# A change to a kernel

A Trainium2 kernel in raw Bass. Each change is traced through the code before it is run; then its result is given, and at the end why.

## The inputs

From the reference program:

~~~python
kernel_name = 'mk_audio_tower_d2_tok_audfeat256_r4_098c61'
~~~

The reference program's inputs, by name, type and shape:

~~~text
x: float32 [32, 375, 64]
L0_tok_w: float32 [5, 1, 64]
L0_tok_b: float32 [64]
L0_tok_gamma: float32 [64]
L0_tok_beta: float32 [64]
L0_tok_alpha: float32 [64]
L0_attn_Wq: float32 [64, 256]
L0_attn_Wk: float32 [64, 256]
L0_attn_Wv: float32 [64, 256]
L0_attn_Wo: float32 [256, 64]
L0_attn_bo: float32 [64]
L0_ffn_hl_w: float32 [4, 16, 64]
L0_ffn_hl_b: float32 [4, 16]
L0_ffn_wq: float32 [4, 4, 16, 16]
L0_ffn_wk: float32 [4, 16, 16]
L0_ffn_wv: float32 [4, 16, 16]
L0_ffn_gate_w: float32 [4, 4, 64]
L0_ffn_gate_b: float32 [4, 4]
L0_ffn_ln_g: float32 [16]
L0_ffn_ln_b: float32 [16]
L0_ffn_fc1_w: float32 [16, 16]
L0_ffn_fc1_b: float32 [16]
L0_ffn_fc2_w: float32 [16, 16]
L0_ffn_fc2_b: float32 [16]
L0_ffn_fnorm_g: float32 [16]
L0_ffn_fnorm_b: float32 [16]
L0_ffn_fgate_w: float32 [4, 64]
L1_attn_Wqkv: float32 [192, 64]
L1_attn_bqkv: float32 [192]
L1_attn_Wproj: float32 [64, 64]
L1_attn_bproj: float32 [64]
L1_attn_temperature: float32 [1, 8, 1, 1]
L1_ffn_gamma: float32 [64]
L1_ffn_beta: float32 [64]
L1_ffn_Wr: float32 [64, 8]
L1_ffn_br: float32 [8]
L1_ffn_W1: float32 [8, 64, 128]
L1_ffn_b1: float32 [8, 128]
L1_ffn_W2: float32 [8, 128, 64]
L1_ffn_b2: float32 [8, 64]
~~~

## The kernel

This version passes the check below. Parts that the changes do not touch are left out, as marked.

~~~python
from contextlib import ExitStack
import numpy as np
import concourse.bass as bass
from concourse import mybir
F32 = mybir.dt.float32
BF16 = mybir.dt.bfloat16
U32 = mybir.dt.uint32
ALU = mybir.AluOpType
ACT = mybir.ActivationFunctionType
AX = mybir.AxisListType
B, T_IN, C = 32, 375, 64
TAPS, STRIDE = 5, 2
N = (T_IN + STRIDE - 1) // STRIDE
PAD = ((N - 1) * STRIDE + TAPS - T_IN) // 2
P = N // 2
HALVES = 2
TILES = B * HALVES
# ... lines 18 to 21 left out
NH, NE, D = 4, 4, 16
TH, TD = 8, 8
E, HID = 8, 128
# ... lines 25 to 28 left out
WEIGHTS = {}
def _place(name, cols):
    start = WEIGHTS["_"] if "_" in WEIGHTS else 0
    WEIGHTS[name] = (start, cols)
    WEIGHTS["_"] = start + cols
for _name, _cols in [
    ("conv", TAPS * C), ("conv_b", C), ("tok_gamma", C), ("tok_beta", C), ("tok_alpha", C),
    ("wq", 256), ("wk", 256), ("wv", 256), ("wo", 2 * C), ("bo", C),
    ("hl_t", 128), ("hl_bt", 1), ("hl", C), ("hl_b", C), ("ewq", NE * 128), ("ewk", 128), ("ewv", C),
# ... lines 38 to 44 stand in the diff
W_COLS = WEIGHTS.pop("_")
def build(nc, x_pad, weights, out, stages=5, only=False, h_in=None):
    with ExitStack() as ctx:
        def sb(name, shape, dt=F32):
            return ctx.enter_context(nc.sbuf_tensor(name, shape, dt))
        stream = sb("stream", [P, TILES, C])
        wsb = sb("wsb", [128, W_COLS])
        ident = sb("ident", [128, 128])
        identb = sb("identb", [P, P], BF16)
# ... lines 54 to 64 stand in the diff
            (alibi_attention, expert_attention, taylor_attention, mixture)[stages - 2](env)
            write_out(env, out)
            return
        if stages >= 2:
            alibi_attention(env)
        if stages >= 3:
            expert_attention(env)
        if stages >= 4:
            taylor_attention(env)
        if stages >= 5:
            mixture(env)
        write_out(env, out)
def clear_semaphores(nc, sems):
    with nc.Block() as block:
        @block.sync
        def _(sp):
# ... lines 81 to 87 stand in the diff
    CHUNKS = B // CH
    COUNT = float(N * C)
    WIN = TAPS * C
    with ExitStack() as ctx:
        def sb(name, shape, dt=F32):
            return ctx.enter_context(nc.sbuf_tensor(name, shape, dt))
        sems = []
        def sem(name):
            sems.append(ctx.enter_context(nc.semaphore(name)))
            return sems[-1]
        window = [sb(f"window{i}", [P, CT, WIN]) for i in range(2)]
        prod = [sb(f"prod{i}", [P, CT, C]) for i in range(TAPS)]
        square = sb("tok_square", [P, CT, C])
# ... lines 101 to 106 stand in the diff
        window_in = [sem("window_in0"), sem("window_in1")]
        window_used = sem("window_used")
        const_set = sem("const_set")
# ... lines 110 to 116 stand in the diff
        block = ctx.enter_context(nc.Block())
        def windows(c, h):
            row = (T_IN + 2 * PAD) * C
            return bass.AP(tensor=x_pad.tensor, offset=c * CH * row + h * P * STRIDE * C,
                           ap=[[STRIDE * C, P], [row, CH], [1, WIN]])
        @block.sync
        def _(sp):
            sp.dma_start(wsb[:], weights).then_inc(weights_in, 16)
# ... lines 125 to 130 left out
        def _(pool):
            nc.gpsimd.memset(ones[:], 1.0).then_inc(const_set, 1)
            nc.gpsimd.memset(neg_half[:], -0.5).then_inc(const_set, 1)
            nc.gpsimd.memset(ident[:], 0.0).then_inc(const_set, 1)
            nc.gpsimd.memset(identb[:], 0.0).then_inc(const_set, 1)
            pool.wait_ge(const_set, 4)
# ... lines 137 to 145 stand in the diff
            for c in range(2 * CHUNKS):
                pe.wait_ge(sums_ready, c + 1)
                nc.tensor.matmul(ps[0:P, 0:CT], ones[:, 0:P], sums[:], start=True, stop=True)\
                    .then_inc(totals_ready, 1)
        @block.vector
        def _(dve):
# ... lines 152 to 162 left out
            dve.wait_ge(weights_in, 16)
            for c in range(CHUNKS):
                y = stream[:, c * CT:(c + 1) * CT, :]
# ... lines 166 to 187 left out
                link(nc.vector.tensor_tensor(rows(y), rows(y), by_row(mean), ALU.subtract))
# ... lines 189 to 205 left out
        self.eng, self.sem, self.base, self.n = eng, sem, 0, 0
# ... lines 207 to 220 left out
def need(eng, sem, value):
    if not (isinstance(value, int) and value <= 0):
        eng.wait_ge(sem, value)
# ... lines 224 to 234 left out
def alibi_attention(env):
    nc, stream, w = env["nc"], env["stream"], env["w"]
    ident, identb, ones, neg_half = env["ident"], env["identb"], env["ones"], env["neg_half"]
    U = HEADS // QUAD
    SLOPES = [0.5 ** (h + 1) for h in range(HEADS)]
    with ExitStack() as ctx:
        def sb(name, shape, dt=F32):
            return ctx.enter_context(nc.sbuf_tensor("al_" + name, shape, dt))
        def psum(name, shape, dt=F32):
            return ctx.enter_context(nc.psum_tensor("al_" + name, shape, dt))
        def sem(name):
            return ctx.enter_context(nc.semaphore("al_" + name))
# ... lines 247 to 256 left out
        xT = sb("xT", [C, N])
# ... lines 258 to 267 left out
        S = psum("S", [128, 3, 512])
        PT = psum("PT", [128, 3, 512])
        O = psum("O", [128, 512])
        X = psum("X", [128, 512])
# ... lines 272 to 281 left out
        block = ctx.enter_context(nc.Block())
        def fill(b, what):
            if isinstance(b, int) and b == 0:
                return {"xT": 4, "k": 5, "q": 6, "v": 7}[what]
            if isinstance(b, int) and b == B - 1:
                return 8 + 5 * (b - 1) + {"out": 0, "tail": 1}[what]
            return b * 5 + 3 + {"xT": 0, "k": 1, "q": 2, "out": 3, "v": 4}[what]
        @block.tensor
        def _(pe):
            def fill_X(n, matmuls):
                need(pe, misc_free, n)
                for k, (dst, a, m, kw) in enumerate(matmuls):
                    last = nc.tensor.matmul(dst, a, m, **kw)
                last.then_inc(misc_full, 1)
            def transposed_x(n, row):
                pe.wait_ge(xn_ready, row + 1)
                fill_X(n, [(X[0:C, h * P:(h + 1) * P], xn[:, h, :], ident[0:P, 0:P], dict(start=True, stop=True))
                           for h in range(HALVES)])
            def project_qk(n, name):
                need(pe, misc_free, n)
                for g in range(U):
                    last = nc.tensor.matmul(X[:, g * N:(g + 1) * N], w(name, C)[:, g * 128:(g + 1) * 128], xT[:],
                                            start=True, stop=True)
                last.then_inc(misc_full, 1)
            def project_v(n):
                need(pe, misc_free, n)
                for h in range(HALVES):
                    last = nc.tensor.matmul(X[0:P, h * 256:(h + 1) * 256], xT[:, h * P:(h + 1) * P], w("wv", C),
                                            start=True, stop=True)
                last.then_inc(misc_full, 1)
            def scores(b, par, g):
# ... lines 313 to 315 left out
                for k in range(3):
# ... lines 317 to 323 left out
                    nc.tensor.matmul(S[0:P, k, 0:2 * N], identb[:], bias, start=False, stop=True).then_inc(s_full, 1)
            def transpose_probs(b, par, g):
# ... lines 326 to 330 left out
                for k in range(3):
                    for j in (range(2 * k, 2 * k + 2) if k < 2 else range(QUAD)):
                        lo = p[:, 1 + j // 2, (j % 2) * N:(j % 2) * N + P]
                        hi = p[:, 1 + j // 2, (j % 2) * N + P:(j % 2) * N + N]
                        if k < 2:
                            nc.tensor.transpose(PT[0:P, k, (j % 2) * N:(j % 2) * N + P], p[:, 0, j * P:(j + 1) * P],
                                                ident[0:P, 0:P])
                            last = nc.tensor.transpose(PT[0:P, k, (j % 2) * N + P:(j % 2) * N + N], lo, ident[0:P, 0:P])
                        else:
                            last = nc.tensor.transpose(PT[0:P, 2, j * P:(j + 1) * P], hi, ident[0:P, 0:P])
# ... lines 341 to 369 left out
            def body(b, par, first, last):
                scores(b, par, 1)
                if not last:
                    transposed_x(fill(b, "xT"), b + 1)
# ... lines 374 to 376 left out
                if not last:
                    pe.wait_ge(misc_free, fill(b, "xT") + 1)
# ... lines 379 to 401 left out
        def _(act):
            def copy_out(n, dst, rows, cols, scale=1.0):
                act.wait_ge(misc_full, n + 1)
                nc.scalar.activation(dst, X[0:rows, 0:cols], ACT.Copy, scale=scale).then_inc(misc_free, 1)
            def flat(t):
                return t.rearrange("p a b -> p (a b)")
            def exps(b, g):
                u = b * U + g
                p = prob[g % 2]
                for k in range(3):
                    act.wait_ge(max_done, 3 * u + k + 1)
                    for j in (range(QUAD) if k == 0 else range(2 * k - 2, 2 * k)):
                        cols = slice(j * P, (j + 1) * P) if k == 0 else slice((j % 2) * N, (j % 2) * N + N)
# ... lines 415 to 418 left out
            def copy_probs(b, g):
                act.wait_ge(pt_full, 3 * (b * U + g) + 1)
                nc.scalar.activation(probT[g % 2][:, 0, :], PT[0:P, 0, 0:2 * N], ACT.Copy).then_inc(pt_act, 1)
            def keys(n, b):
                need(act, kpad_ready, b)
                act.wait_ge(misc_full, n + 1)
                nc.scalar.activation(flat(kT[:]), X[:, 0:U * N], ACT.Copy).then_inc(misc_free, 1)
                act.wait_ge(misc_free, n + 1)
                act.sem_inc(kT_ready, 1)
            def body(b, par, first, last):
                exps(b, 1)
                if not last:
                    copy_out(fill(b, "xT"), xT[:], C, N)
# ... lines 432 to 439 left out
            copy_out(0, xT[:], C, N)
# ... lines 441 to 446 left out
        def _(pool):
# ... lines 448 to 469 left out
            def rstds(b):
# ... lines 471 to 473 left out
                nc.gpsimd.tensor_tensor(rstd[:], variance[:], neg_half[:, 0:HALVES], ALU.pow).then_inc(rstd_ready, 1)
# ... lines 475 to 488 left out
        def _(dve):
            steps = Steps(dve, dve_step)
            PER_ROW = 8
            def statistics(b):
                for h in range(HALVES):
                    steps.mark(nc.vector.bn_stats(stats[:, h, :], stream[:, b * HALVES + h, :]))
                steps.settle()
                dve.sem_inc(stats_settled, 1)
# ... lines 497 to 499 left out
            def normalise(b):
                dve.wait_ge(stats_ready, b + 1)
                dve.wait_ge(rstd_ready, b + 1)
                for h in range(HALVES):
                    last = nc.vector.tensor_scalar(xn[:, h, :], stream[:, b * HALVES + h, :], moments[:, h, 0:1],
                                                   rstd[:, h:h + 1], ALU.subtract, ALU.mult)
# ... lines 506 to 520 left out
            def divide(b, g):
# ... lines 522 to 524 left out
                dve.sem_inc(o_free, 1)
                dve.sem_inc(onT_ready, 1)
            def add_out(n, b):
# ... lines 528 to 531 left out
                dve.sem_inc(misc_free, 1)
                y = stream[:, bass.ds(b * HALVES, HALVES), :]
# ... lines 534 to 555 left out
def expert_attention(env):
    nc, stream, w = env["nc"], env["stream"], env["w"]
    ident, identb, neg_half = env["ident"], env["identb"], env["neg_half"]
    residual = env["residual"]
    residual_rows(env, residual)
# ... lines 561 to 563 left out
    with ExitStack() as ctx:
        def sb(name, shape, dt=F32):
            return ctx.enter_context(nc.sbuf_tensor("ex_" + name, shape, dt))
        def two(name, shape, dt=F32):
            return [sb(f"{name}{i}", shape, dt) for i in range(2)]
        def psum(name, shape):
            return ctx.enter_context(nc.psum_tensor("ex_" + name, shape, F32))
# ... lines 571 to 582 left out
        xT = sb("xT", [C, N])
# ... lines 584 to 598 left out
        top = sb("top", [P, HALVES * NH])
# ... lines 600 to 614 left out
        R = psum("R", [128, 3, 512])
        T = psum("T", [128, 3, 512])
        O = psum("O", [128, 512])
        X = psum("X", [128, 512])
        names = """consts stats_set settled aggregate stats_ready var_set rstd_ready xn_ready kT_ready kpad_ready xT_full xT_used
            sx_full sx_used k_full q01_full q01_used q23_full q23_used v_full v_used m_full m_used pickA_full
            pickA_used pickB_full pickB_used fxT_full fxT_used fc1_full fc1_used fc2_full fc2_used r_full r_used
            t_full t_used causal_done o_full o_used gate_ready gexp_ready gs_ready mixed_ready v8_ready r8_ready
            fx_ready h1m_ready v9_ready r9_ready fout_ready fprod_ready fgate_ready fexp_ready dve_step""".split()
        sem = {n: ctx.enter_context(nc.semaphore("ex_" + n)) for n in names}
        CONSTS = 17
        DEPTH = 6
        block = ctx.enter_context(nc.Block())
        def valid(r):
            return not isinstance(r, int) or 0 <= r < B
        def row_halves(r):
            return stream[:, bass.ds(r * HALVES, HALVES), :]
# ... lines 632 to 636 left out
        FILLS = [("xT", FRONT), ("m1", UNIT), ("sx", FRONT), ("m2", UNIT), ("pickA", TAIL), ("fc2", FIN),
                 ("k", FRONT), ("m3", UNIT), ("q01", FRONT), ("pickB", TAIL), ("fxT", MLP),
                 ("q23", FRONT), ("m0", FRONT), ("v", FRONT), ("fc1", MLP)]
        USES = {"xT": "xT_used", "sx": "sx_used", "pickA": "pickA_used", "fc2": "fc2_used", "k": "kT_ready",
# ... lines 641 to 643 left out
        def use_before(t, name):
            i = [n for n, _ in FILLS].index(name) - 1
# ... lines 646 to 659 left out
        def _(pool):
# ... lines 661 to 689 left out
            def body(t, par):
                u = (par + 0) % 2
                for e in range(NE):
# ... lines 693 to 700 left out
                    if valid(r):
                        p = pT[e % 2]
                        pool.wait_ge(sem["t_used"], 3 * (r * NE + e) + 3)
                        pool.sem_inc(sem["settled"], 1)
# ... lines 705 to 716 left out
                    if e == 0 and valid(r):
                        pool.wait_ge(sem["v8_ready"], r + 1)
                        nc.gpsimd.tensor_tensor(r8[:], v8[:], neg_half[:, 0:8], ALU.pow).then_inc(sem["r8_ready"], 1)
                    r = t - FIN
                    if e == 2 and valid(r):
                        pool.wait_ge(sem["v9_ready"], r + 1)
                        nc.gpsimd.tensor_tensor(r9[:], v9[:], neg_half[:, 0:8], ALU.pow).then_inc(sem["r9_ready"], 1)
# ... lines 724 to 739 left out
        def _(pe):
# ... lines 741 to 855 left out
        def _(act):
            def used(name, dst, rows, cols, func=ACT.Copy, **kw):
                nc.scalar.activation(dst, X[rows, cols], func, **kw).then_inc(sem[name], 1)
            def body(t, par):
# ... lines 860 to 862 left out
                for e in range(NE):
                    if valid(rf):
                        if e == 0:
                            act.wait_ge(sem["xT_full"], rf + 1)
# ... lines 867 to 899 left out
                    if e == 2 and valid(rt):
                        act.wait_ge(sem["gate_ready"], rt + 1)
# ... lines 902 to 908 left out
                    if e == 3 and valid(rm):
                        act.wait_ge(sem["fc1_full"], rm + 1)
                        used("fc1_used", h1T[:], slice(0, C), slice(0, N), ACT.Relu, bias=w("fc1_b", C))
# ... lines 912 to 914 left out
        def _(dve):
# ... lines 916 to 925 left out
            def scale_shift(dst, z, r, gamma, beta, ready):
                link(tt(heads(z), heads(z), r[:].unsqueeze(2).broadcast_to([P, HALVES * NH, D]), ALU.mult))
                link(tt(z[:], z[:], over_halves(gamma), ALU.mult))
                tt(dst[:], z[:], over_halves(beta), ALU.add).then_inc(sem[ready], 1)
            def body(t, par):
                rf, ru, rt, rm, rn, rl = t - FRONT, t - UNIT, t - TAIL, t - MLP, t - FIN, t - LAST
                odd = 1 - par
                for e in range(NE):
# ... lines 934 to 948 left out
                    if e == 0 and valid(rl):
                        dve.wait_ge(sem["fprod_ready"], HALVES * (rl + 1))
                        link(red(fgate[:], fprod[:], AX.X, ALU.add))
                        link(red(top[:, 0:HALVES], fgate[:], AX.X, ALU.max))
                        tt(fgate[:], fgate[:], top[:, 0:HALVES].unsqueeze(2).broadcast_to([P, HALVES, NH]), ALU.subtract)\
                            .then_inc(sem["fgate_ready"], 1)
                    if e == 0 and valid(rm):
# ... lines 956 to 959 left out
                        link(tt(cent[:], cent[:], residual[:], ALU.add))
                        centre(cent, v8, "v8_ready")
                    if e == 1 and valid(rl):
                        dve.wait_ge(sem["fexp_ready"], rl + 1)
                        link(red(top[:, 0:HALVES], fexp[:], AX.X, ALU.add))
                        link(nc.vector.reciprocal(top[:, 0:HALVES], top[:, 0:HALVES]))
                        link(tt(fexp[:], fexp[:], top[:, 0:HALVES].unsqueeze(2).broadcast_to([P, HALVES, NH]), ALU.mult))
# ... lines 967 to 974 left out
                    if e == 3 and valid(rt):
                        dve.wait_ge(sem["gexp_ready"], rt + 1)
                        flat = gate_exp[:].rearrange("p h n e -> p (h n) e")
                        link(red(top[:], flat, AX.X, ALU.add))
                        link(nc.vector.reciprocal(top[:], top[:]))
                        tt(gate[:].rearrange("p h n e -> p (h n) e"), flat,
                           top[:].unsqueeze(2).broadcast_to([P, HALVES * NH, NE]), ALU.mult).then_inc(sem["gs_ready"], 1)
# ... lines 982 to 984 left out
                    if e == 0 and valid(t):
                        for h in range(HALVES):
                            last = nc.vector.bn_stats(stats[:, h, :], stream[:, t * HALVES + h, :])
                        last.then_inc(sem["stats_set"], 1)
                        dve.wait_ge(sem["stats_set"], t + 1)
                        dve.sem_inc(sem["aggregate"], 1)
# ... lines 991 to 996 left out
                    if e == 2 and valid(t):
                        dve.wait_ge(sem["rstd_ready"], t + 1)
                        need(dve, sem["xT_full"], t)
                        for h in range(HALVES):
                            last = ts(xn[:, h, :], stream[:, t * HALVES + h, :], moments[:, h, 0:1], rstd[:, h:h + 1],
                                      ALU.subtract, ALU.mult)
# ... lines 1003 to 1017 left out
                    if e == 2 and valid(rt):
# ... lines 1019 to 1022 left out
                        link(red(top[:], flat, AX.X, ALU.max))
                        tt(flat, flat, top[:].unsqueeze(2).broadcast_to([P, HALVES * NH, NE]), ALU.subtract)\
                            .then_inc(sem["gate_ready"], 1)
# ... lines 1026 to 1034 left out
def residual_rows(env, residual):
    nc, stream, w, ident, neg_half = env["nc"], env["stream"], env["w"], env["ident"], env["neg_half"]
    with ExitStack() as ctx:
        def sb(name, shape, dt=F32):
            return ctx.enter_context(nc.sbuf_tensor("re_" + name, shape, dt))
        ROWS = NH * HALVES
# ... lines 1041 to 1045 left out
        xT = sb("xT", [C, ROWS, P])
        XT = ctx.enter_context(nc.psum_tensor("re_XT", [128, 2, 512], F32))
        SX = ctx.enter_context(nc.psum_tensor("re_SX", [128, 512], F32))
        stats_set, moments_ready, var_set, rstd_ready, xn_ready, xT_full, xT_ready, sx_full, stored = [
            ctx.enter_context(nc.semaphore("re_" + n)) for n in
            "stats_set moments_ready var_set rstd_ready xn_ready xT_full xT_ready sx_full stored".split()]
        ctx.callback(clear_semaphores, nc, [stats_set, moments_ready, var_set, rstd_ready, xn_ready, xT_full, xT_ready,
                                            sx_full, stored])
        block = ctx.enter_context(nc.Block())
        @block.vector
        def _(dve):
            for i in range(ROWS):
                nc.vector.bn_stats(stats[:, i, :], stream[:, i, :]).then_inc(stats_set, 1)
# ... lines 1059 to 1062 left out
            for i in range(ROWS):
                nc.vector.tensor_scalar(xn[:, i, :], stream[:, i, :], moments[:, i, 0:1], rstd[:, i:i + 1], ALU.subtract,
                                        ALU.mult).then_inc(xn_ready, 1)
            dve.wait_ge(sx_full, 1)
            nc.vector.tensor_tensor(residual[:].rearrange("p h (n d) -> p n h d", n=NH),
                                    SX[0:P, 0:ROWS * D].rearrange("p (n h d) -> p n h d", n=NH, h=HALVES),
                                    w("hl_b", P).rearrange("p (n d) -> p n d", n=NH).unsqueeze(2)
                                    .broadcast_to([P, NH, HALVES, D]), ALU.add).then_inc(stored, 1)
        @block.gpsimd
        def _(pool):
# ... lines 1073 to 1077 left out
            nc.gpsimd.tensor_tensor(rstd[:], eps[:], neg_half[:, 0:ROWS], ALU.pow).then_inc(rstd_ready, 1)
        @block.tensor
        def _(pe):
            for i in range(ROWS):
                pe.wait_ge(xn_ready, i + 1)
                last = nc.tensor.matmul(XT[0:C, i // 4, (i % 4) * P:(i % 4 + 1) * P], xn[:, i, :], ident[0:P, 0:P],
                                        start=True, stop=True)
            last.then_inc(xT_full, 1)
            pe.wait_ge(xT_ready, 1)
            for i in range(ROWS):
                last = nc.tensor.matmul(SX[0:P, i * D:(i + 1) * D], xT[:, i, :],
# ... lines 1089 to 1091 left out
        def _(act):
            act.wait_ge(xT_full, 1)
            nc.scalar.activation(xT[:].rearrange("p (k i) n -> p k (i n)", k=2), XT[0:C, :, 0:4 * P], ACT.Copy)\
                .then_inc(xT_ready, 1)
# ... lines 1096 to 1109 left out
def taylor_attention(env):
    nc, stream, w = env["nc"], env["stream"], env["w"]
    ident, ones = env["ident"], env["ones"]
# ... lines 1113 to 1119 left out
    with ExitStack() as ctx:
        def sb(name, shape, dt=F32):
            return ctx.enter_context(nc.sbuf_tensor("ta_" + name, shape, dt))
        def two(name, shape, dt=F32):
            return [sb(f"{name}{i}", shape, dt) for i in range(2)]
        def psum(name, dt=F32):
            return ctx.enter_context(nc.psum_tensor("ta_" + name, [128, 512], dt))
        def sem(name):
            return ctx.enter_context(nc.semaphore("ta_" + name))
# ... lines 1129 to 1133 left out
        xT = two("xT", [C, N])
# ... lines 1135 to 1157 left out
        XT, QKV, KV, QQ0, QQ1, QT, Y, OUT = [psum(n) for n in ("XT", "QKV", "KV", "QQ0", "QQ1", "QT", "Y", "OUT")]
        (consts, stats_set, var_set, moments_ready, std_ready, rstd_set, xn_ready, xT_full, xT_ready, qkv_full,
         qkv_ready, squares_ready, v1_ready, norm2_ready, norm_ready, factor_set, qkn_ready, qq_ready, kk_ready,
         qqT_full, qqT_ready, kv_full, kv_ready, y_full, rec_set, y_ready, yT_full, yT_ready, out_full,
         added_set, stored, settled) = [sem(n) for n in (
             "consts stats_set var_set moments_ready std_ready rstd_set xn_ready xT_full xT_ready qkv_full "
             "qkv_ready squares_ready v1_ready norm2_ready norm_ready factor_set qkn_ready qq_ready kk_ready "
             "qqT_full qqT_ready kv_full kv_ready y_full rec_set y_ready yT_full yT_ready out_full "
             "added_set stored settled").split()]
        CONSTS = 22
        DEPTH = 8
        block = ctx.enter_context(nc.Block())
        def valid(r):
            return not isinstance(r, int) or 0 <= r < B
        def row_halves(r):
            return stream[:, bass.ds(r * HALVES, HALVES), :]
# ... lines 1174 to 1178 left out
        def _(pool):
# ... lines 1180 to 1220 left out
        def _(pe):
            def body(t, par):
                r = t - 7
                p = (par + 7) % 2
                if valid(r):
                    pe.wait_ge(y_ready, r + 1)
                    need(pe, added_set, r)
                    pe.sem_inc(settled, 1)
                    for h in range(HALVES):
                        last = nc.tensor.transpose(OUT[0:C, h * P:(h + 1) * P], y[p][:, h].rearrange("p a b -> p (a b)"),
                                                   ident[0:P, 0:P])
# ... lines 1232 to 1234 left out
                if valid(r):
                    pe.wait_ge(qq_ready, HALVES * (r + 1))
                    need(pe, qqT_ready, 3 * r)
                    for c, (head, n) in enumerate(CHUNKS):
                        for h in range(HALVES):
                            last = nc.tensor.transpose((QQ0, QQ1)[c // 2][0:n * F, (c % 2) * N + h * P:(c % 2) * N + h * P + P],
                                                       qq[p][:, h, head:head + n].rearrange("p a d i -> p (a d i)"),
                                                       ident[0:P, 0:P])
                        if c in (1, CH - 1):
                            last.then_inc(qqT_full, 1)
                    for h in range(HALVES):
                        last = nc.tensor.transpose(QT[0:C, h * P:(h + 1) * P], qkn[p][:, h, 0:C], ident[0:P, 0:P])
# ... lines 1247 to 1262 left out
                if valid(r):
# ... lines 1264 to 1266 left out
                    for h in range(HALVES):
# ... lines 1268 to 1270 left out
                        for c, (head, n) in enumerate(CHUNKS):
# ... lines 1272 to 1274 left out
                    last.then_inc(y_full, 1)
# ... lines 1276 to 1285 left out
                if valid(r):
                    pe.wait_ge(xT_ready, r + 1)
                    need(pe, qkv_ready, r)
                    for h in range(HALVES):
                        last = nc.tensor.matmul(QKV[0:P, h * 192:(h + 1) * 192], xT[p][:, h * P:(h + 1) * P],
# ... lines 1291 to 1294 left out
                if valid(r):
                    pe.wait_ge(xn_ready, r + 1)
                    need(pe, xT_ready, r)
                    pe.sem_inc(settled, 1)
                    for h in range(HALVES):
                        last = nc.tensor.transpose(XT[0:C, h * P:(h + 1) * P], xn[p][:, h, :], ident[0:P, 0:P])
                    last.then_inc(xT_full, 1)
# ... lines 1302 to 1304 left out
        def _(act):
            def body(t, par):
                r, p = t - 7, (par + 7) % 2
                if valid(r):
                    act.wait_ge(yT_full, r + 1)
                    nc.scalar.activation(yT[p][:], OUT[0:C, 0:N], ACT.Copy).then_inc(yT_ready, 1)
# ... lines 1311 to 1319 left out
                if valid(r):
                    need(act, y_full, r - 1)
                    for i, bank in enumerate((QQ0, QQ1)):
# ... lines 1323 to 1325 left out
                        nc.scalar.activation(qqT[p][0:rows, c:c + n, :].rearrange("p a b -> p (a b)"),
                                             bank[0:rows, 0:n * N], ACT.Copy).then_inc(qqT_ready, 1)
                    act.wait_ge(qqT_full, 3 * r + 3)
                    nc.scalar.activation(qT[p][0:C], QT[0:C, 0:N], ACT.Copy).then_inc(qqT_ready, 1)
                r, p = t - 4, par
                if valid(r):
                    need(act, y_full, r - 1)
                    nc.scalar.activation(v1[p][:, :, :, 0:TD],
                                         qkv[p][:, :, 2 * C:3 * C].rearrange("p a (b c) -> p a b c", c=TD), ACT.Copy,
# ... lines 1335 to 1340 left out
                if valid(r):
                    act.wait_ge(xT_full, r + 1)
                    nc.scalar.activation(xT[p][:], XT[0:C, 0:N], ACT.Copy).then_inc(xT_ready, 1)
# ... lines 1344 to 1346 left out
        def _(dve):
            def body(t, par):
                r, p = t - 1, (par + 1) % 2
                if valid(r):
# ... lines 1351 to 1353 left out
                    for h in range(HALVES):
                        last = nc.vector.tensor_scalar(xn[p][:, h, :], stream[:, r * HALVES + h, :], moments[p][:, h, 0:1],
                                                       rstd[:, h:h + 1], ALU.subtract, ALU.mult)
                    last.then_inc(xn_ready, 1)
                r, p = t, par
                if valid(r):
                    for h in range(HALVES):
                        nc.vector.bn_stats(stats[:, h, :], stream[:, r * HALVES + h, :]).then_inc(stats_set, 1)
                    dve.wait_ge(stats_set, HALVES * (r + 1))
                    dve.sem_inc(var_set, 1)
# ... lines 1364 to 1408 left out
                if valid(r):
                    dve.wait_ge(y_full, r + 1)
# ... lines 1411 to 1423 left out
                if valid(r):
                    dve.wait_ge(out_full, r + 1)
                    need(dve, stored, r)
                    nc.vector.tensor_tensor(added[:], OUT[0:P, 256:256 + HALVES * C].rearrange("p (h c) -> p h c", h=HALVES),
                                            w("bproj", P).unsqueeze(1).broadcast_to([P, HALVES, C]), ALU.add)\
                        .then_inc(added_set, 1)
                r = t - 7
                if valid(r):
                    dve.wait_ge(added_set, r + 1)
                    nc.vector.tensor_tensor(row_halves(r), row_halves(r), added[:], ALU.add).then_inc(stored, 1)
            dve.wait_ge(consts, CONSTS)
# ... lines 1435 to 1455 stand in the diff
        which = sb("which", [P, HALVES, E], U32)
        whichf = two("whichf", [P, HALVES, 2])
        behind = two("behind", [P, HALVES])
        half_tanh = two("half_tanh", [P, HALVES])
        share = sb("share", [P, HALVES, 2])
        number = sb("number", [P, E])
        pick = sb("pick", [P, 2, HALVES, E])
        gate = two("gate", [P, HALVES, E])
# ... lines 1464 to 1478 stand in the diff
            return not isinstance(r, int) or 0 <= r < B
        def row_halves(r):
            return stream[:, bass.ds(r * HALVES, HALVES), :]
        def over_halves(name):
            return w(name, P).unsqueeze(1).broadcast_to([P, HALVES, w(name, P).shape[1]])
        @block.gpsimd
        def _(pool):
            nc.gpsimd.iota(number[:], pattern=[[1, E]], base=0, channel_multiplier=0,
                           allow_small_or_imprecise_dtypes=True).then_inc(consts, 1)
            def body(t, par):
                r, p = t - 1, 1 - par
                if valid(r):
                    pool.wait_ge(var_ready, r + 1)
# ... lines 1492 to 1497 stand in the diff
            def body(t, par):
                r, p = t - 6, par
                if valid(r):
                    for h in range(HALVES):
                        pe.wait_ge(h_ready, E * (r + 1))
                        need(pe, y_used, HALVES * r)
                        for e in range(E):
                            last = nc.tensor.matmul(YB[h][0:P, e * C:(e + 1) * C], hT[p][:, e, h * P:(h + 1) * P],
                                                    w("w2")[:, e * C:(e + 1) * C], start=True, stop=True)
                        last.then_inc(y_full, 1)
                r, p = t - 8, par
                if valid(r):
                    pe.wait_ge(gateT_ready, r + 1)
                    need(pe, b2_used, r)
                    for h in range(HALVES):
                        last = nc.tensor.matmul(B2[0:P, h * C:(h + 1) * C], gateT[p][:, h * P:(h + 1) * P],
                                                w("b2", E), start=True, stop=True)
                    last.then_inc(b2_full, 1)
                r, p = t - 4, par
                if valid(r):
# ... lines 1518 to 1531 stand in the diff
                if valid(r):
                    pe.wait_ge(gate_ready, r + 1)
                    need(pe, gateT_ready, r)
                    for h in range(HALVES):
                        last = nc.tensor.matmul(GT[0:E, h * P:(h + 1) * P], gate[p][:, h, :], ident[0:P, 0:P],
                                                start=True, stop=True)
# ... lines 1538 to 1548 stand in the diff
        def _(act):
            def body(t, par):
                r, p = t - 5, 1 - par
                if valid(r):
                    act.wait_ge(behind_ready, r + 1)
                    need(act, share_set, r - 1)
                    nc.scalar.activation(half_tanh[p][:], behind[p][:], ACT.Tanh, scale=0.5).then_inc(tanh_ready, 1)
                r, p = t - 4, par
                if valid(r):
                    need(act, y_full, HALVES * (r - 1))
                    for e in range(E):
                        if e % 2 == 0:
                            act.wait_ge(h_full, E // 2 * r + e // 2 + 1)
                        nc.scalar.activation(hT[p][:, e, :], HB[e // 2 % 2][:, (e % 2) * N:(e % 2 + 1) * N], ACT.Gelu,
                                             bias=w("b1")[:, e:e + 1]).then_inc(h_ready, 1)
                r, p = t - 7, 1 - par
                if valid(r):
                    act.wait_ge(gateT_full, r + 1)
                    need(act, b2_full, r - 1)
                    nc.scalar.activation(gateT[p][:], GT[0:E, 0:N], ACT.Copy).then_inc(gateT_ready, 1)
                r, p = t - 3, 1 - par
# ... lines 1570 to 1576 stand in the diff
            def body(t, par):
                r, p = t - 6, par
                if valid(r):
                    dve.wait_ge(tanh_ready, r + 1)
                    for k, sign in ((0, -0.5), (1, 0.5)):
                        last = nc.vector.tensor_scalar(share[:, :, k], half_tanh[p][:], sign, 0.5, ALU.mult, ALU.add)
# ... lines 1583 to 1588 left out
                    last.then_inc(pick_set, 1)
                    dve.wait_ge(pick_set, r + 1)
                    need(dve, gateT_full, r - 1)
                    nc.vector.tensor_tensor(gate[p][:], pick[:, 0], pick[:, 1], ALU.add).then_inc(gate_ready, 1)
                r, p = t - 5, 1 - par
                if valid(r):
                    dve.wait_ge(logits_full, r + 1)
                    nc.vector.tensor_tensor(logits[:], LG[0:P, 0:HALVES * E].rearrange("p (h e) -> p h e", h=HALVES),
                                            over_halves("br"), ALU.add).then_inc(logits_set, 1)
                    dve.wait_ge(logits_set, r + 1)
                    dve.sem_inc(stats_settled, 1)
# ... lines 1600 to 1604 left out
                    nc.vector.tensor_tensor(behind[p][:], best[p][:, :, 1], best[p][:, :, 0], ALU.subtract)\
# ... lines 1606 to 1612 left out
                if valid(r):
                    dve.wait_ge(gate_ready, r + 1)
                    for h in range(HALVES):
                        dve.wait_ge(y_full, HALVES * r + h + 1)
                        nc.vector.tensor_tensor(weighted[:, h], YB[h][0:P, :].rearrange("p (e c) -> p e c", e=E),
                                                gate[p][:, h, :].unsqueeze(2).broadcast_to([P, E, C]), ALU.mult)\
                            .then_inc(y_used, 1)
                r, p = t - 8, par
                if valid(r):
                    dve.wait_ge(b2_full, r + 1)
                    nc.vector.tensor_tensor(row_halves(r), row_halves(r),
                                            B2[0:P, 0:HALVES * C].rearrange("p (h c) -> p h c", h=HALVES),
                                            ALU.add).then_inc(b2_used, 1)
                r, p = t - 6, par
                if valid(r):
                    dve.wait_ge(y_used, HALVES * (r + 1))
                    for h in range(HALVES):
                        last = nc.vector.tensor_reduce(mixed[:, h, :], weighted[:, h].rearrange("p e c -> p c e"), AX.X, ALU.add)
                    last.then_inc(mixed_set, 1)
                    dve.wait_ge(mixed_set, r + 1)
                    nc.vector.tensor_tensor(row_halves(r), row_halves(r), mixed[:], ALU.add).then_inc(stored, 1)
                r, p = t - 2, par
                if valid(r):
                    dve.wait_ge(rstd_ready, r + 1)
                    for h in range(HALVES):
                        last = nc.vector.tensor_scalar(xn[:, h, :], stream[:, r * HALVES + h, :], moments[p][:, h, 0:1],
                                                       rstd[p][:, h:h + 1], ALU.subtract, ALU.mult)
                    last.then_inc(xn_set, 1)
# ... lines 1641 to 1647 stand in the diff
                    for h in range(HALVES):
                        last = nc.vector.bn_stats(stats[:, h, :], stream[:, r * HALVES + h, :])
                    last.then_inc(stats_set, 1)
                    dve.wait_ge(stats_set, r + 1)
                    dve.sem_inc(stats_settled, 1)
                    for h in range(HALVES):
# ... lines 1654 to 1661 left out
def reload(env, h_in):
    nc, stream = env["nc"], env["stream"]
    with ExitStack() as ctx:
        written = ctx.enter_context(nc.semaphore("reload"))
        block = ctx.enter_context(nc.Block())
        @block.sync
        def _(sp):
            o = h_in.rearrange("b (h p) c -> h p b c", h=HALVES)
            for h in range(HALVES):
                sp.dma_start(stream[:, h:TILES:HALVES, :], o[h]).then_inc(written, 16)
            sp.wait_ge(written, 32)
def write_out(env, out):
    nc, stream = env["nc"], env["stream"]
    with ExitStack() as ctx:
        written = ctx.enter_context(nc.semaphore("written"))
        block = ctx.enter_context(nc.Block())
        @block.sync
        def _(sp):
            o = out.rearrange("b (h p) c -> h p b c", h=HALVES)
            for h in range(HALVES):
                sp.dma_start(o[h], stream[:, h:TILES:HALVES, :]).then_inc(written, 16)
            sp.wait_ge(written, 16 * HALVES)
def lay_out(a):
    big = np.zeros((128, W_COLS), np.float32)
    def at(name):
        s, n = WEIGHTS[name]
        return big[:, s:s + n]
    def rows(name, v):
        at(name)[:, :] = np.broadcast_to(np.reshape(v, (1, -1)), (128, v.size))
# ... lines 1691 to 1695 left out
    for dst, src in (("wq", "Wq"), ("wk", "Wk"), ("wv", "Wv")):
        at(dst)[0:C] = a["L0_attn_" + src]
    for g in range(2):
        at("wo")[:, g * C:(g + 1) * C] = a["L0_attn_Wo"][g * 128:(g + 1) * 128]
    rows("bo", a["L0_attn_bo"])
    at("hl_bt")[:, 0] = 1.0
    for n in range(NH):
        r, c = slice(32 * n, 32 * n + D), slice(D * n, D * n + D)
        at("hl_t")[0:C, r] = a["L0_ffn_hl_w"][n].T
        at("hl_bt")[r, 0] = a["L0_ffn_hl_b"][n]
        at("hl")[0:C, c] = a["L0_ffn_hl_w"][n].T
        at("ewk")[r, r] = a["L0_ffn_wk"][n].T
        at("ewv")[r, c] = a["L0_ffn_wv"][n].T
        at("fc1")[c, c] = a["L0_ffn_fc1_w"].T
        at("fc2")[c, c] = a["L0_ffn_fc2_w"].T
        at("fc1_b")[c, 0] = a["L0_ffn_fc1_b"]
        for e in range(NE):
            at("ewq")[r, 128 * e + 32 * n:128 * e + 32 * n + D] = a["L0_ffn_wq"][n, e].T
            pick = at("pick")[:, 84 * e:84 * (e + 1)]
# ... lines 1715 to 1721 left out
        rows(dst, np.tile(a["L0_ffn_" + src], NH))
    rows("fgate", a["L0_ffn_fgate_w"])
    at("wproj")[0:C, 0:C] = a["L1_attn_Wproj"].T
    at("wqkv")[0:C] = a["L1_attn_Wqkv"].T
    rows("bqkv", a["L1_attn_bqkv"])
    rows("bproj", a["L1_attn_bproj"])
# ... lines 1728 to 1737 stand in the diff
    return big
def kernel(**inputs):
    import numpy as _np
    import concourse.bacc as _bacc
    from concourse.bass_utils import run_bass_kernel_spmd as _run
    arrays = {k: _np.asarray(v) for k, v in inputs.items()}
# ... lines 1744 to 1751 left out
~~~

## The check

Each version is built for the chip and then run in the instruction-level simulator with its race detector on. The run must end, and the outputs must be finite and agree with the reference within bounds. A version can fail by a data race, a semaphore race, a deadlock, NaN or inf, wrong values, a read of memory that it has not written, or a refusal by the build. The simulator fills memory that was never written with NaN and refuses most reads of bytes that still belong to an earlier tile.

## Change 1, to the kernel above

~~~diff
--- before.py
+++ after.py
@@ -38,7 +38,7 @@
     ("pick", NE * 84), ("gate_b", 16), ("ln_g", C), ("ln_b", C), ("fc1", 128), ("fc1_b", 1),
     ("fc2", C), ("fc2_b", C), ("fn_g", C), ("fn_b", C), ("fgate", NH * C),
     ("wqkv", 192), ("bqkv", 192), ("wproj", C), ("bproj", C), ("temp", TH),
-    ("gamma", C), ("beta", C), ("wr", E), ("br", E), ("w1", E * HID), ("b1", E), ("w2", E * C),
+    ("gamma", C), ("beta", C), ("br", E), ("w1", E * HID), ("wr", E), ("b1", E), ("w2", E * C),
     ("b2", C),
 ]:
     _place(_name, _cols)
@@ -54,11 +54,12 @@
         ones = sb("ones", [P, 128])
         neg_half = sb("neg_half", [P, 64])
         residual = sb("residual", [P, HALVES, C])
+        w_parts = sb("w_parts", [128, 3, E * (HID + 1)], BF16)
         def w(name, rows=128):
             a, n = WEIGHTS[name]
             return wsb[0:rows, a:a + n]
         env = dict(nc=nc, stream=stream, w=w, ident=ident, identb=identb, ones=ones,
-                   neg_half=neg_half, residual=residual)
+                   neg_half=neg_half, residual=residual, w_parts=w_parts)
         tokenizer(env, x_pad, weights, wsb)
         if only:
             reload(env, h_in)
@@ -81,7 +82,7 @@
             for s in sems:
                 sp.sem_clear(s)
 def tokenizer(env, x_pad, weights, wsb):
-    nc, stream, w = env["nc"], env["stream"], env["w"]
+    nc, stream, w, w_parts = env["nc"], env["stream"], env["w"], env["w_parts"]
     ident, identb, ones, neg_half = env["ident"], env["identb"], env["ones"], env["neg_half"]
     CH = 4
     CT = CH * HALVES
@@ -101,6 +102,7 @@
         sums = sb("tok_sums", [P, CT])
         mean = sb("tok_mean", [P, CH])
         var = sb("tok_var", [P, CH])
+        rest = sb("tok_rest", [128, E * (HID + 1)])
         rstd = sb("tok_rstd", [P, CH])
         ps = ctx.enter_context(nc.psum_tensor("tok_ps", [128, 512], F32))
         weights_in = sem("weights_in")
@@ -110,7 +112,7 @@
         tok_dve = sem("tok_dve")
         tok_squared = sem("tok_squared")
         tok_rstd_set = sem("tok_rstd_set")
-        tok_pool = sem("tok_pool")
+        parts_set = sem("parts_set")
         sums_ready = sem("sums_ready")
         totals_ready = sem("totals_ready")
         ctx.callback(clear_semaphores, nc, sems)
@@ -137,9 +139,26 @@
             for m, n in ((ident, 128), (identb, P)):
                 nc.gpsimd.affine_select(out=m[:], in_=m[:], compare_op=ALU.not_equal, fill=1.0, base=0,
                                         pattern=[[-1, n]], channel_multiplier=1).then_inc(const_set, 1)
+            pool.wait_ge(weights_in, 16)
+            start, _ = WEIGHTS["w1"]
+            whole = wsb[:, start:start + E * (HID + 1)]
             for c in range(CHUNKS):
                 pool.wait_ge(tok_squared, 2 * c + 1)
                 nc.gpsimd.tensor_tensor(rstd[:], var[:], neg_half[:, 0:CH], ALU.pow).then_inc(tok_rstd_set, 1)
+                if c == 0:
+                    nc.gpsimd.tensor_copy(w_parts[:, 0], whole).then_inc(parts_set, 1)
+                if c == 1:
+                    pool.wait_ge(parts_set, 1)
+                    nc.gpsimd.tensor_tensor(rest[:], whole, w_parts[:, 0], ALU.subtract).then_inc(parts_set, 1)
+                if c == 2:
+                    pool.wait_ge(parts_set, 2)
+                    nc.gpsimd.tensor_copy(w_parts[:, 1], rest[:]).then_inc(parts_set, 1)
+                if c == 3:
+                    nc.gpsimd.tensor_copy(w_parts[:, 2], w_parts[:, 0]).then_inc(parts_set, 1)
+                if c == 4:
+                    pool.wait_ge(parts_set, 4)
+                    nc.gpsimd.tensor_tensor(w_parts[0:C, 2], rest[0:C], w_parts[0:C, 1], ALU.subtract)\
+                        .then_inc(parts_set, 1)
         @block.tensor
         def _(pe):
             pe.wait_ge(const_set, 2)
@@ -1435,21 +1454,24 @@
             skewed_loop(dve, body, DEPTH)
 def mixture(env):
     nc, stream, w = env["nc"], env["stream"], env["w"]
-    ident, neg_half = env["ident"], env["neg_half"]
+    ident, identb, neg_half, w_parts = env["ident"], env["identb"], env["neg_half"], env["w_parts"]
+    PAIRS = ((0, 0), (0, 1), (1, 2))
     with ExitStack() as ctx:
         def sb(name, shape, dt=F32):
             return ctx.enter_context(nc.sbuf_tensor("mo_" + name, shape, dt))
         def two(name, shape, dt=F32):
             return [sb(f"{name}{i}", shape, dt) for i in range(2)]
-        def psum(name):
-            return ctx.enter_context(nc.psum_tensor("mo_" + name, [128, 512], F32))
+        def psum(name, dt=F32):
+            return ctx.enter_context(nc.psum_tensor("mo_" + name, [128, 2048 // mybir.dt.size(dt)], dt))
         stats = sb("stats", [P, HALVES, 6])
         moments = [sb(f"moments{i}", [P, HALVES, 2]) for i in range(2)]
         var = two("var", [P, HALVES])
         rstd = two("rstd", [P, HALVES])
         xn = sb("xn", [P, HALVES, C])
         xg = two("xg", [P, HALVES, C])
-        xT = two("xT", [C, N])
+        xs = two("xs", [P, HALVES, 4, C], BF16)
+        rest = two("rest", [P, HALVES, C])
+        xT = two("xT", [128, 2, N], BF16)
         hT = two("hT", [HID, E, N])
         logits = sb("logits", [P, HALVES, E])
         best = two("best", [P, HALVES, E])
@@ -1464,15 +1486,16 @@
         gateT = two("gateT", [E, N])
         weighted = sb("weighted", [P, HALVES, E, C])
         mixed = sb("mixed", [P, HALVES, C])
-        XT, LG, GT, B2, H0, H1, Y0, Y1 = [psum(n) for n in "XT LG GT B2 H0 H1 Y0 Y1".split()]
+        XT = psum("XT", BF16)
+        LG, GT, B2, H0, H1, Y0, Y1 = [psum(n) for n in "LG GT B2 H0 H1 Y0 Y1".split()]
         HB, YB = (H0, H1), (Y0, Y1)
         names = ("consts stats_set stats_settled moments_ready var_ready rstd_ready xn_set xg_ready xT_full xT_ready "
                  "h_full h_ready logits_full logits_set best_set behind_ready tanh_ready whichf_ready share_set "
-                 "pick_set gate_ready y_full y_used weighted_set mixed_set gateT_full gateT_ready b2_full b2_used stored").split()
+                 "pick_set gate_ready y_full y_used weighted_set mixed_set gateT_full gateT_ready b2_full b2_used stored parts_ready fence").split()
         (consts, stats_set, stats_settled, moments_ready, var_ready, rstd_ready, xn_set, xg_ready, xT_full, xT_ready,
          h_full, h_ready, logits_full, logits_set, best_set, behind_ready, tanh_ready, whichf_ready, share_set,
          pick_set, gate_ready, y_full, y_used, weighted_set, mixed_set, gateT_full, gateT_ready, b2_full,
-         b2_used, stored) = [ctx.enter_context(nc.semaphore("mo_" + n)) for n in names]
+         b2_used, stored, parts_ready, fence) = [ctx.enter_context(nc.semaphore("mo_" + n)) for n in names]
         DEPTH = 8
         block = ctx.enter_context(nc.Block())
         def valid(r):
@@ -1492,6 +1515,21 @@
                     need(pool, xn_set, 2 * (r - 1))
                     nc.gpsimd.tensor_tensor(rstd[p][:], var[p][:], neg_half[:, 0:HALVES], ALU.pow)\
                         .then_inc(rstd_ready, 1)
+                r, p = t - 3, 1 - par
+                if valid(r):
+                    pool.wait_ge(xg_ready, r + 1)
+                    need(pool, xT_full, r - 1)
+                    pool.sem_inc(fence, 1)
+                    nc.gpsimd.tensor_copy(xs[p][:, :, 0], xg[p][:]).then_inc(parts_ready, 1)
+                    nc.gpsimd.tensor_copy(xs[p][:, :, 2], xg[p][:]).then_inc(parts_ready, 1)
+                    pool.wait_ge(parts_ready, 5 * r + 2)
+                    nc.gpsimd.tensor_tensor(rest[p][:], xg[p][:], xs[p][:, :, 0], ALU.subtract).then_inc(parts_ready, 1)
+                    pool.wait_ge(parts_ready, 5 * r + 3)
+                    pool.sem_inc(fence, 1)
+                    nc.gpsimd.tensor_copy(xs[p][:, :, 1], rest[p][:]).then_inc(parts_ready, 1)
+                    pool.wait_ge(parts_ready, 5 * r + 4)
+                    nc.gpsimd.tensor_tensor(xs[p][:, :, 3], rest[p][:], xs[p][:, :, 1], ALU.subtract)\
+                        .then_inc(parts_ready, 1)
             skewed_loop(pool, body, DEPTH)
         @block.tensor
         def _(pe):
@@ -1518,14 +1556,17 @@
                     pe.wait_ge(xT_ready, r + 1)
                     need(pe, logits_set, r)
                     for h in range(HALVES):
-                        last = nc.tensor.matmul(LG[0:P, h * E:(h + 1) * E], xT[p][:, h * P:(h + 1) * P], w("wr", C),
-                                                start=True, stop=True)
+                        for n, (a, b) in enumerate(PAIRS):
+                            last = nc.tensor.matmul(LG[0:P, h * E:(h + 1) * E], xT[p][:, a, h * P:(h + 1) * P],
+                                                    w_parts[:, b, E * HID:E * HID + E], start=(n == 0), stop=(n == 2))
                     last.then_inc(logits_full, 1)
                     for e in range(E):
                         if e % 2 == 0:
                             need(pe, h_ready, E * r + e - 2)
-                        last = nc.tensor.matmul(HB[e // 2 % 2][:, (e % 2) * N:(e % 2 + 1) * N],
-                                                w("w1", C)[:, e * HID:(e + 1) * HID], xT[p][:], start=True, stop=True)
+                        for n, (a, b) in enumerate(PAIRS):
+                            last = nc.tensor.matmul(HB[e // 2 % 2][:, (e % 2) * N:(e % 2 + 1) * N],
+                                                    w_parts[:, b, e * HID:(e + 1) * HID], xT[p][:, a, :],
+                                                    start=(n == 0), stop=(n == 2))
                         if e % 2:
                             last.then_inc(h_full, 1)
                 r, p = t - 7, 1 - par
@@ -1538,11 +1579,13 @@
                     last.then_inc(gateT_full, 1)
                 r, p = t - 3, 1 - par
                 if valid(r):
-                    pe.wait_ge(xg_ready, r + 1)
+                    pe.wait_ge(parts_ready, 5 * (r + 1))
                     need(pe, xT_ready, r)
-                    for h in range(HALVES):
-                        last = nc.tensor.matmul(XT[0:C, h * P:(h + 1) * P], xg[p][:, h, :], ident[0:P, 0:P],
-                                                start=True, stop=True)
+                    for k in range(2):
+                        for h in range(HALVES):
+                            last = nc.tensor.transpose(XT[:, k * N + h * P:k * N + (h + 1) * P],
+                                                       xs[p][:, h, 2 * k:2 * k + 2, :].rearrange("p a c -> p (a c)"),
+                                                       identb[:])
                     last.then_inc(xT_full, 1)
             skewed_loop(pe, body, DEPTH)
         @block.scalar
@@ -1570,7 +1613,8 @@
                 if valid(r):
                     act.wait_ge(xT_full, r + 1)
                     need(act, h_full, E // 2 * (r - 1))
-                    nc.scalar.activation(xT[p][:], XT[0:C, 0:N], ACT.Copy).then_inc(xT_ready, 1)
+                    nc.scalar.activation(xT[p][:].rearrange("p a n -> p (a n)"), XT[:, 0:2 * N], ACT.Copy)\
+                        .then_inc(xT_ready, 1)
             skewed_loop(act, body, DEPTH)
         @block.vector
         def _(dve):
@@ -1641,7 +1685,7 @@
                     dve.wait_ge(xn_set, 2 * r + 1)
                     nc.vector.tensor_tensor(xn[:], xn[:], over_halves("gamma"), ALU.mult).then_inc(xn_set, 1)
                     dve.wait_ge(xn_set, 2 * r + 2)
-                    need(dve, xT_full, r - 1)
+                    need(dve, parts_ready, 5 * (r - 1))
                     nc.vector.tensor_tensor(xg[p][:], xn[:], over_halves("beta"), ALU.add).then_inc(xg_ready, 1)
                 r, p = t, par
                 if valid(r):
@@ -1728,10 +1772,12 @@
     rows("temp", a["L1_attn_temperature"])
     rows("gamma", a["L1_ffn_gamma"])
     rows("beta", a["L1_ffn_beta"])
-    at("wr")[0:C] = a["L1_ffn_Wr"]
+    for half in (slice(0, C), slice(C, 2 * C)):
+        at("wr")[half] = a["L1_ffn_Wr"]
     rows("br", a["L1_ffn_br"])
     for e in range(E):
-        at("w1")[0:C, e * HID:(e + 1) * HID] = a["L1_ffn_W1"][e]
+        for half in (slice(0, C), slice(C, 2 * C)):
+            at("w1")[half, e * HID:(e + 1) * HID] = a["L1_ffn_W1"][e]
         at("b1")[:, e] = a["L1_ffn_b1"][e]
         at("w2")[:, e * C:(e + 1) * C] = a["L1_ffn_W2"][e]
     at("b2")[0:E] = a["L1_ffn_b2"]
~~~

### Trace

1. The hunks, in order.
 - Weight table: `wr` moves behind `w1`.
 - `build`: new `w_parts` [128, 3, 1032] BF16, passed in `env`.
 - `tokenizer`: new `tok_rest` [128, 1032] F32; semaphore `tok_pool` becomes `parts_set`; Pool gets a wait on `weights_in` and one step of weight splitting in each of chunks 0 to 4.
 - `mixture` set-up: `XT` becomes a BF16 PSUM tensor; new `xs`, `rest`; `xT` becomes [128, 2, N] BF16; new semaphores `parts_ready`, `fence`.
 - Pool body: splits `xg` into `xs`, five increments a row.
 - PE: three BF16 matmuls per group; `XT` filled by four BF16 transposes.
 - ACT: copies `XT[:, 0:2 * N]`.
 - DVE: the wait before rewriting `xg` moves from `xT_full` to `parts_ready`.
 - `lay_out`: `wr` and `w1` are written to both partition halves.

2. Is `whole` exactly `w1` followed by `wr`? The order is `("br", E), ("w1", E * HID), ("wr", E)`, so columns start..start+1023 are `w1` and the next 8 are `wr`; 8*129 = 1032. The router reads `E * HID:E * HID + E`, columns 1024..1031. Other users go by name through `WEIGHTS`. All 128 partitions of `wsb` come from one DMA, and `lay_out` starts from zeros, so no byte is unwritten.

3. Weight splitting on Pool. `pool.wait_ge(weights_in, 16)` is the full count, which the Trainium skill's DMA page gives as the point when all data has landed. `CHUNKS` is 32/4 = 8, so c reaches 4.
 - c=0 writes part 0, count 1.
 - c=1 waits 1, writes `rest`, count 2.
 - c=2 waits 2, writes part 1, count 3.
 - c=3 reads part 0, already covered by the wait for 1, and writes part 2, count 4.
 - c=4 waits 4, which needs all four increments, then reads `rest` and part 1 and overwrites part 2 rows 0..63.

 Could c=4 overtake the copy at c=3? The wait for 4 covers it. The end of the block separates these writes from the later stages, and `sem("parts_set")` enters `sems`, so it is cleared like the rest. The printed lines show no use of `tok_pool`; some tokenizer lines are left out.

4. Does the arithmetic give the right product? Let x be x0+x1+x2 and W be W0+W1+W2. `xT[:, 0]` holds x0 in rows 0..63 and x1 in rows 64..127; `xT[:, 1]` holds x0 then x2. Parts 0 and 1 hold the same split in both halves thanks to `lay_out`. Part 2 holds W2 in rows 0..63 and W0 in rows 64..127. `PAIRS` then gives x0W0+x1W0, x0W1+x1W1 and x0W2+x2W0. The omitted products, such as x1W2, are of the order of fp32 rounding. Zero rows in the upper half would have broken this; both halves are filled.

5. Pool in `mixture`, row r at t=r+3, with p=r%2. DVE writes `xg[p]` at t=r+2 with p=par, also r%2.
 - Row 0: waits `xg_ready` 1; two copies bring `parts_ready` to 2; the wait for 2 admits `rest`, count 3; the wait for 3 admits plane 1, count 4; the wait for 4 admits plane 3, count 5.
 - Row 10: starts from 50; the waits are 52, 53 and 54; it ends at 55.
 - Row 31: ends at 160.

 Could an older increment satisfy a wait? Every number requires all previous increments plus those of this row, and the two unordered copies share one wait for both. Dependent Pool instructions each have a completion wait, which the skill's GPSIMD page requires where cores may differ. `fence` is only incremented, by Pool alone, and nothing waits on it.

6. Reuse of buffers.
 - `xs[p]` of row r was last read by the transposes of row r-2. `need(pool, xT_full, r - 1)` means rows 0..r-2 are transposed.
 - `xg[p]` at row r: its readers are now among the Pool operations of row r-2; `need(dve, parts_ready, 5 * (r - 1))` covers all five of them. For r=2 the value is 5, the end of row 0.
 - `rest[p]`: row r-1's wait for 5(r-1)+2 proves row r-2 complete.
 - `XT`: PE waits `xT_ready` r, so ACT has read row r-1.
 - `xT[p]`: ACT waits `h_full` 4(r-1), the end of row r-2's expert matmuls. The router matmuls precede them, and the skill says matmuls complete in program order.

7. Does the transpose meet PSUM's rules? Input `xs[p][:, h, 2k:2k+2, :]` is [94, 128] contiguous, `identb` is [94, 94] BF16, and the output is [128, 94] BF16. Starts are elements 0, 94, 188 and 282, that is bytes 0, 188, 376 and 564, each a multiple of 4, and every run of 94 is even. The PSUM page says pairs on aligned words land at their own addresses. The output ends at byte 752 of a 2048-byte bank. The bank count stays at eight, since `XT` is 1024 two-byte columns. ACT may read BF16 from PSUM, and it reads only the 376 columns written.

8. Accumulation flags. In `LG`, h=0 runs n=0,1,2 and finishes before h=1 issues its `start`. In `HB`, even e finishes before odd e starts in the same bank. A later `start` clears bits but not data, so finished groups survive. Shapes: [128,94] by [128,8] gives [94,8]; [128,128] by [128,188] gives [128,188]. Both operands of each matmul are BF16 with K=128. The increments remain on the last matmul, n=2.

9. Could the moved waits form a cycle? Pool at tick t needs `xg` of row t-3, which DVE produces at t-1 from `rstd` made by Pool at t-2. Pool also needs PE's transpose of row t-5 at tick t-2. PE at t needs Pool at t; DVE at t needs `parts_ready` from Pool at t-1. Every edge points to an earlier tick, or to Pool's same tick from PE. Pool does not wait for PE's tick t, so no loop appears.

10. Space and operands. The persistent growth is 6192 bytes and `tok_rest` adds 4128 in the tokenizer; full totals for the attention stages cannot be formed. Pool touches only SBUF. Its subtractions take F32 and BF16 inputs; they are elementwise, not accumulations. Semaphore count grows by two. `skewed_loop` is left out, but the body form and `DEPTH` are unchanged.

11. No fault follows from the printed lines. The riskiest new access is Pool's rewriting of `xs[p]` while PE may still transpose it, closed by `need(pool, xT_full, r - 1)`; close behind is DVE's rewriting of `xg`, closed by `5 * (r - 1)`. Remaining doubt lies in build details and unseen lines. The forecast is a pass.

Verdict before the run: it passes the check (chance of passing: 83 in 100).

### Result

The version passed the check.

## Why change 1 passed

A near version failed with a data race:

~~~text
RaceCondition: Serialization hazard (Pool instruction with Q7 core 4 reading SBUF partitions 64-79 then Pool instruction with Q7 core 0 reading SBUF partitions 64-79): the earlier instruction is Pool instruction #20 and engine Pool is only synchronized with Pool instructions through #18 when the current instruction issues; two Q7 cores both reading, or both writing, the same 16 SBUF partitions at the same time can corrupt data and hang the Pool engine (seen on trn2 hardware). Make the Pool engine wait for the earlier instruction's completion before it issues the current one.
Earlier instruction:
[cut]
~~~

From that version to this one (the hunks that bear on the fault; 3 others are left out):

~~~diff
--- before.py
+++ after.py
@@ -143,5 +143,4 @@
             start, _ = WEIGHTS["w1"]
             whole = wsb[:, start:start + E * (HID + 1)]
-            top, low = slice(0, C), slice(C, 128)
             for c in range(CHUNKS):
                 pool.wait_ge(tok_squared, 2 * c + 1)
@@ -156,9 +155,9 @@
                     nc.gpsimd.tensor_copy(w_parts[:, 1], rest[:]).then_inc(parts_set, 1)
                 if c == 3:
-                    pool.wait_ge(parts_set, 3)
-                    nc.gpsimd.tensor_tensor(w_parts[top, 2], rest[top], w_parts[top, 1], ALU.subtract)\
+                    nc.gpsimd.tensor_copy(w_parts[:, 2], w_parts[:, 0]).then_inc(parts_set, 1)
+                if c == 4:
+                    pool.wait_ge(parts_set, 4)
+                    nc.gpsimd.tensor_tensor(w_parts[0:C, 2], rest[0:C], w_parts[0:C, 1], ALU.subtract)\
                         .then_inc(parts_set, 1)
-                if c == 4:
-                    nc.gpsimd.tensor_copy(w_parts[low, 2], w_parts[low, 0]).then_inc(parts_set, 1)
         @block.tensor
         def _(pe):
~~~

The easiest place to break was the third weight part, whose two row halves differ. The rule comes from the message: two Q7 cores both reading the same 16 partitions need a completion wait between their instructions. Pool cores count from an operand's start partition.

In the near version, chunk 4 issued `nc.gpsimd.tensor_copy(w_parts[low, 2], w_parts[low, 0])`, starting at partition 64. Its core 0 therefore reads 64-79. The chunk's `pow` just before it starts at 0, covers 94 partitions and reads 64-79 with core 4. Pool does not wait for that `pow` before it issues the copy. It is likely #20: synchronization through #18 leaves the chunk 3 subtraction and this `pow` outstanding.

The passing version uses `nc.gpsimd.tensor_copy(w_parts[:, 2], w_parts[:, 0])`, then overwrites `w_parts[0:C, 2]`. The printed Pool splitting operands all start at partition 0, so the same core serves the same partitions each time. The overwrite is ordered after the copy by `pool.wait_ge(parts_set, 4)`.

In `mixture`, the dependent pieces have waits such as `pool.wait_ge(parts_ready, 5 * r + 4)`, also from start 0. Nothing printed waits on `fence`, and the message does not point to it.

On a chip. No chip run of this version is shown, and a pass in the simulator leaves that open.

The trace in hindsight. Step 3 came nearest: it found the wait for 4 that orders the overwrite. It did not test start partitions, so the hazard seen in the near version was never examined. Step 5 asked for waits where cores may differ, but only between dependent Pool instructions.

Step 9 is false in "Every edge points to an earlier tick, or to Pool's same tick from PE": at `t - 3`, ACT's `act.wait_ge(xT_full, r + 1)` also points to PE's same tick. That PE block does not wait on ACT's same tick. PE's `t - 4` block does, through `need(pe, h_ready, E * r + e - 2)`, but only for expert pairs whose matmuls it has already issued, so no cycle follows.

The result settles step 10's space doubt and the build doubt in step 11. Step 3 (`tok_pool`) and step 10 (`skewed_loop`) touched left-out lines.

To carry over. When Pool work is split by partition range, compare each operand's start partition with those of still-unfinished Pool instructions, reads included; where a shifted start puts another core on the same 16 partitions and both instructions read, or both write, them, the later one needs a completion wait or an explicit drain before it.
